# A change to a kernel

A Trainium2 kernel in raw Bass. Each change is traced through the code before it is run; then its result is given, and at the end why.

## The inputs

The reference program's inputs, by name, type and shape:

~~~text
x: float32 [6250, 128]
src: int32 [206250]
dst: int32 [206250]
edge_type_9: int32 [206250]
L0_gnn_W_msg: float32 [128, 128]
L0_gnn_b_msg: float32 [128]
L0_gnn_edge_embed: float32 [9, 128]
L0_gnn_W_ih: float32 [384, 128]
L0_gnn_W_hh: float32 [384, 128]
L0_gnn_b_ih: float32 [384]
L0_gnn_b_hh: float32 [384]
L1_gnn_fc_weight: float32 [128, 128]
L1_gnn_attn: float32 [1, 1, 128]
L1_gnn_eps: float32 [1]
~~~

## The kernel

This version passes the check below. Parts that the changes do not touch are left out, as marked.

~~~python
from contextlib import ExitStack, contextmanager
import concourse.bass as bass
from concourse import mybir
F32 = mybir.dt.float32
F32R = mybir.dt.float32r
F16 = mybir.dt.float16
BF16 = mybir.dt.bfloat16
I32 = mybir.dt.int32
I16 = mybir.dt.int16
ALU = mybir.AluOpType
ACT = mybir.ActivationFunctionType
AX = mybir.AxisListType
RMAX = bass.bass_isa.ReduceOp.max
P = 128
# ... lines 15 to 22 left out
NODES = P
QUAD = 4
W = 6
CG = P // W
ROWS = CG * W
GB = ROWS // CG
# ... lines 29 to 35 left out
PIECE_B = 4
PIECE = 512
# ... lines 38 to 40 left out
def graph_layers(nc, x, src, dst, edge_type, W_msg, b_msg, edge_embed, W_ih, W_hh, b_ih, b_hh,
                 fc_weight, attn, eps, out):
    N, D = x.shape
    E = src.shape[0]
    NT = edge_embed.shape[0]
# ... lines 46 to 48 left out
    QN = QUAD * NODES
    NQ = -(-N // QN)
    NTL = NQ * QUAD
    SPANS = -(-N // P)
    NPAD = NTL * NODES
# ... lines 54 to 57 left out
    CT = GC * GROUP
    CGN = CT // CG
    NBK = -(-CT // ROWS)
    CTX = NBK * P
# ... lines 62 to 68 stand in the diff
    YW = 2 * D
    GW = YW + NT + (YW + NT) % 2
# ... lines 71 to 79 stand in the diff
    column_of = nc.dram_tensor("column_of", [1, P * KW], I32).ap()
    edge_of = nc.dram_tensor("edge_of", [1, P * KW], I32).ap()
    first_row = nc.dram_tensor("first_row", [1, P * KW], F32).ap()
# ... lines 83 to 89 stand in the diff
            return ctx.enter_context(nc.sbuf_tensor(name, shape, dt))
        def psum(name, shape, dt, ctx):
            return ctx.enter_context(nc.psum_tensor(name, shape, dt))
        def sem(name):
            return whole.enter_context(nc.semaphore(name))
        sums = sb("sums", [P, NPAD], F32)
# ... lines 96 to 100 left out
        ident = sb("ident", [P, P], F32)
        ident_b = sb("ident_b", [P, P], BF16)
        wT = sb("wT", [P, 8, D], F32)
        table = sb("table", [NT, D], F32)
# ... lines 105 to 112 left out
        moments = sb("moments", [NODES, NTL, 2], F32)
# ... lines 114 to 125 stand in the diff
            with eng.Fori(0, bodies) as k:
# ... lines 127 to 138 left out
        y_parts = sb("y_parts", [P, HI, YW], F32R, layer0)
# ... lines 140 to 146 left out
        with ExitStack() as ph:
            tiles_i = sb("tiles_i", [P, 3, NBK, P], I32, ph)
            dst_t = sb("dst_t", [P, TILES], F32, ph)
# ... lines 150 to 162 stand in the diff
            row_i = sb("row_i", [P, 2], I32, ph)
# ... lines 164 to 166 left out
            base_f = sb("base_f", [P, NBK], F32, ph)
# ... lines 168 to 174 left out
            bmsg = sb("bmsg", [NT, D], F32, ph)
# ... lines 176 to 193 left out
            x_ps = w_ps[:].rearrange("p (u i) f -> p u (i f)", u=2)
# ... lines 195 to 201 stand in the diff
            stage_in = [sem(f"stage_in{i}") for i in range(2)]
            weights_in = sem("weights_in")
            small_in = sem("small_in")
            iota_done = sem("iota_done")
# ... lines 206 to 213 stand in the diff
            pads_done = sem("pads_done")
            base_done = sem("base_done")
# ... lines 216 to 221 stand in the diff
            dst_done = sem("dst_done")
            turned = sem("turned0")
            turned_out = sem("turned_out")
            hi_cut = sem("hi_cut")
            lo_cut = sem("lo_cut")
# ... lines 227 to 234 left out
            skip_p, skip_l = (GE - rem) // GROUP, (GE - rem) % GROUP
# ... lines 236 to 241 stand in the diff
                return k * PIECE_B, min((k + 1) * PIECE_B, HI)
            with nc.Block() as block:
                @block.sync
                def _(sp):
                    sp.wait_ge(tiles_set, 1)
# ... lines 247 to 257 stand in the diff
                    at, p0 = full * GE, skip_p
# ... lines 259 to 262 left out
                        at, p0 = at + GROUP - skip_l, p0 + 1
# ... lines 264 to 277 stand in the diff
                    if br:
                        sp.dma_start(dst_left[bf * ROWS:CT, :], left_f[0:br, bf, :]).then_inc(left_out, 16)
                    sp.wait_ge(dst_done, 1)
                    sp.dma_start(dst_left[CT:TILES, :].rearrange("t e -> (t e)").rearrange("(g p j) -> p g j", p=P,
                                                                                       j=GROUP),
# ... lines 283 to 301 stand in the diff
                                       pattern=[[-CG, GB], [0, CG]], channel_multiplier=1).then_inc(heads_done, 1)
                    pool.affine_select(out=spread_of[:], in_=spread_of[:], compare_op=ALU.not_equal, fill=1.0,
                                       base=0, pattern=[[-CG, GB], [-1, CG], [0, W]], channel_multiplier=1
                                       ).then_inc(heads_done, 1)
                    pool.iota(iota_i[:], pattern=[[1, P]], base=0, channel_multiplier=0).then_inc(iota_done, 1)
# ... lines 307 to 314 stand in the diff
                def _(act):
# ... lines 316 to 322 left out
                    act.dma_start(table[:], edge_embed).then_inc(small_in, 16)
# ... lines 324 to 329 left out
                    def copy_table(j):
                        act.wait_ge(turned, j + 1)
                        whole_banks = NBK // 4
                        rest = NBK % 4 * ROWS
                        if rest:
                            act.copy(tab[:, j, whole_banks * 4 * ROWS:NBK * ROWS], t_ps[:, whole_banks, 0:rest])
                        act.copy(tab[:, j, 0:whole_banks * 4 * ROWS].rearrange("p (b c) -> p b c", b=whole_banks),
                                 t_ps[:, 0:whole_banks, 0:4 * ROWS]).then_inc(turned_out, 1)
                    def copy_x(k):
# ... lines 339 to 363 stand in the diff
                        for b in range(NBK):
                            t = pe.transpose(in_banks(b), what[:, b, :], ident[0:ROWS, 0:ROWS])
                        t.then_inc(turned, 1)
                    pe.wait_ge(weights_in, 64)
                    pe.wait_ge(select_done, 1)
                    for i in range(8):
                        pe.transpose(w_ps[:, i, :], raw[:, i, :], ident[:]).then_inc(w_turned, 1)
# ... lines 371 to 377 left out
                    pe.wait_ge(low_done, 1)
                    turn(low_f)
                    pe.wait_ge(base_done, 4)
                    for g in range(GB):
                        mm = pe.matmul(small_ps[0:ROWS, 256 + g * NBK:256 + (g + 1) * NBK],
                                       spread_of[0:ROWS, g, :, :].rearrange("p t d -> p (t d)"),
                                       from_head[0:ROWS, :], start=True, stop=True)
# ... lines 385 to 429 stand in the diff
                    dve.memset(tab[:, :, CT:], 0.0)
                    dve.memset(ones[:], 1.0)
# ... lines 432 to 455 stand in the diff
                    dve.tensor_tensor(heads[0:ROWS, :, :],
                                      base_f[0:ROWS, :].unsqueeze(2).to_broadcast([ROWS, NBK, GB]),
# ... lines 458 to 465 left out
                    dve.tensor_scalar(row_i[:, 1:2], row_i[:, 0:1], 43.0, None, ALU.mult).then_inc(rows_set, 1)
# ... lines 467 to 470 left out
                    dve.scalar_tensor_tensor(out=row_f[:, 1:2], in0=row_i[:, 1:2], scalar=-float(W),
# ... lines 472 to 484 stand in the diff
                                      ).then_inc(coding, 1)
                    dve.tensor_scalar(good, near, float(W), None, ALU.is_lt).then_inc(coding, 1)
                    dve.wait_ge(coding, 6)
                    dve.scalar_tensor_tensor(out=good, in0=near, scalar=0.0, in1=good, op0=ALU.is_ge, op1=ALU.mult
                                             ).then_inc(coding, 1)
                    dve.wait_ge(coding, 7)
                    dve.scalar_tensor_tensor(out=good, in0=away, scalar=float(P), in1=good, op0=ALU.is_lt,
                                             op1=ALU.mult).then_inc(coding, 1)
                    dve.wait_ge(coding, 8)
# ... lines 494 to 515 left out
                    dve.wait_ge(coding, 10)
# ... lines 517 to 519 left out
                    dve.tensor_tensor(far[:], far[:], dst_t[:, last], ALU.add).then_inc(prep, 1)
                    dve.wait_ge(prep, 2)
                    dve.wait_ge(ext_done, 3)
# ... lines 523 to 530 stand in the diff
# ... lines 531 to 533 left out
                    dve.tensor_single_scalar(win_i[:], span_i[:], 7, ALU.arith_shift_right).then_inc(prep, 1)
                    dve.wait_ge(prep, 6)
                    dve.tensor_scalar(nwin[:], win_i[:], 1.0, None, ALU.add).then_inc(prep, 1)
                    dve.wait_ge(prep, 7)
                    dve.tensor_tensor_scan(upto[:], unit[:], nwin[:], 0.0, ALU.mult, ALU.add).then_inc(prep, 1)
# ... lines 539 to 549 left out
# ... lines 550 to 555 stand in the diff
                    dve.tensor_copy(last_past[:], past[:, :, NG - 1])
# ... lines 557 to 568 stand in the diff
                    dve.wait_ge(prep, 19)
                    dve.scalar_tensor_tensor(out=first_k[:], in0=of_k[:, 2, :], scalar=float(P), in1=of_k[:, 1, :],
                                             op0=ALU.mult, op1=ALU.add).then_inc(prep, 1)
# ... lines 572 to 576 left out
                    dve.tensor_scalar(first_k[:], first_k[:], float(N - 1), None, ALU.min).then_inc(tables_done, 1)
                    dve.wait_ge(tables_done, 3)
                    dve.tensor_copy(first_ki[:], first_k[:]).then_inc(prep, 1)
# ... lines 580 to 586 stand in the diff
            cols_sb = sb("cols", [P, 2, HI, ROWS], F32R, ph)
# ... lines 588 to 605 left out
            zeroed0 = sem("zeroed0")
# ... lines 607 to 616 left out
# ... lines 617 to 627 stand in the diff
            dl_done = sem("dl_done0")
# ... lines 629 to 655 left out
            with nc.Block() as block:
                @block.sync
                def _(sp):
# ... lines 659 to 668 stand in the diff
# ... lines 669 to 671 left out
                    with every_left(sp) as k:
                        at_body = sp.snap(body, min_val=0, max_val=P * KW - 1)
                        col = column(sp, at_body)
# ... lines 675 to 687 stand in the diff
                        sp.dma_start(first_now[:], first_row[:, bass.ds(at_body, 1)].to_broadcast([P, 1])
# ... lines 689 to 695 left out
                def _(pool):
                    pool.wait_ge(left_out, 16 * (2 + (CT % ROWS > 0)))
# ... lines 698 to 710 stand in the diff
# ... lines 711 to 713 left out
                def _(dve):
# ... lines 715 to 725 left out
                    def base_of(g):
                        return dve.value_load(base_i[:].rearrange("o b g -> o (b g)")[:, bass.ds(g, 1)],
                                              min_val=0, max_val=N - 1)
                    def begin_body(j, now_at):
# ... lines 730 to 743 stand in the diff
                            type_now[:, c * CHUNK:(c + 1) * CHUNK].unsqueeze(2).to_broadcast([P, CHUNK, NT]),
                            iota_f[:, 0:NT].unsqueeze(1).to_broadcast([P, CHUNK, NT]), ALU.is_equal)
# ... lines 746 to 750 left out
                        if c == NC - 1:
                            dve.wait_ge(hot_done, NC * j + NC + 1)
                            dve.sem_inc(body_taken, 1)
# ... lines 754 to 764 left out
                    def make_pair(k, first, p=None, r=None):
                        for h in range(2):
# ... lines 767 to 773 stand in the diff
# ... lines 774 to 800 left out
# ... lines 801 to 807 stand in the diff
                                place_of(g - 1, 1 - h)
                    dve.sem_inc(added, 1)
                    dve.sem_inc(body_added, 1)
                    dve.sem_inc(body_taken, 1)
                    dve.sem_inc(hot_done, 1)
                    dve.memset(body_s[:], 0.0).then_inc(zeroed0, 1)
# ... lines 814 to 879 left out
                def _(pe):
# ... lines 881 to 946 left out
# ... lines 947 to 956 stand in the diff
                    ready(CGN - 1)
                    apply(CGN - 1, 1, 0, HI)
# ... lines 959 to 967 left out
        nodes = sb("nodes", [NODES, NTL, D], F32)
        work = sb("work", [P, WIDE], F32)
        with ExitStack() as ph:
# ... lines 971 to 979 left out
            x_ps = psum("x_ps1", [P, 2, QN], F32, ph)
# ... lines 981 to 1015 left out
                    def turn_x(q):
                        i = sum(q0 <= q for q0, q1 in loads) - 1
                        pe.wait_ge(nodes_in[i], 16 * (1 + (i == len(loads) - 1 and fr > 0)))
                        if (q + 1) * QUAD > ft:
                            pe.wait_ge(nodes_set, 1)
                        if q >= 2:
                            pe.wait_ge(xt_copied, q - 1)
                        for i in range(QUAD):
                            t = pe.transpose(x_ps[:, q % 2, i * NODES:(i + 1) * NODES],
                                             nodes[:, q * QUAD + i, :], ident[:])
                        t.then_inc(xt_done, 1)
# ... lines 1027 to 1062 left out
                    def copy_x(q):
                        act.wait_ge(xt_done, q + 1)
                        act.copy(work[:, cols_of(q)], x_ps[:, q % 2, :]).then_inc(xt_copied, 1)
# ... lines 1066 to 1131 left out
        proj = work[0:NODES, 0:NTL * D].rearrange("p (t f) -> p t f", f=D)
        with ExitStack() as ph:
# ... lines 1134 to 1147 left out
            f_copied = sem("f_copied")
# ... lines 1149 to 1156 stand in the diff
                def _(dve):
                    for q in range(NQ + 2):
# ... lines 1159 to 1228 left out
                def _(sp):
                    sp.dma_start(dst_f[:], dst_rows).then_inc(d_in, 16)
                    def store_quad(h, b):
# ... lines 1232 to 1243 stand in the diff
            whot = sb("whot", [P, NS, STEP, P], F32, ph)
# ... lines 1245 to 1286 left out
            dl_done = sem("dl_done1")
            whot_done = sem("whot_done")
# ... lines 1289 to 1295 stand in the diff
            near_added = sem("near_added")
# ... lines 1297 to 1300 left out
            with nc.Block() as block:
                @block.sync
                def _(sp):
                    def load_first(k):
                        sp.dma_start(first_t[:], first_row[:, bass.ds(k, 1)].to_broadcast([P, 1])).then_inc(first_in, 16)
# ... lines 1306 to 1328 left out
                    sp.wait_ge(parts_out, 16 * NQ)
                    for h in range(2):
# ... lines 1331 to 1341 stand in the diff
                        col_next, edges_next = column(sp, k + 1), edges_at(sp, k + 1)
# ... lines 1343 to 1357 stand in the diff
                        sp.wait_ge(win_in[h], bodies * 16 + 16)
# ... lines 1359 to 1374 stand in the diff
# ... lines 1375 to 1377 left out
                def _(dve):
# ... lines 1379 to 1390 left out
                    def score(c, n):
                        dve.wait_ge(l_done, n + 3)
                        for i in range(STEP):
                            mm = dve.tensor_tensor_reduce(l_s[:, i, :], l_s[:, i, :], a_all[:], 1.0, 0.0,
# ... lines 1395 to 1441 left out
                    with every_body(dve) as k:
                        for c in range(NS):
# ... lines 1444 to 1447 left out
                            for i in range(STEP):
                                mm = dve.tensor_tensor_reduce(pr_s[:, i, :], el[:, i, :], er[:, i, :], 1.0, 0.0,
                                                              ALU.mult, ALU.add, q_s[:, c, i:i + 1])
                            mm.then_inc(q_done, 1)
# ... lines 1452 to 1454 left out
# ... lines 1455 to 1461 stand in the diff
                            dve.wait_ge(q_done, n + 1)
                            dve.tensor_tensor(er, el, er, ALU.add).then_inc(s_done, 1)
# ... lines 1464 to 1700 left out
~~~

## The check

Each version is built for the chip and then run in the instruction-level simulator with its race detector on. The run must end, and the outputs must be finite and agree with the reference within bounds. A version can fail by a data race, a semaphore race, a deadlock, NaN or inf, wrong values, a read of memory that it has not written, or a refusal by the build. The simulator fills memory that was never written with NaN and refuses most reads of bytes that still belong to an earlier tile. The race detector takes semaphore waits and drains, with what follows from them, as order. Queue order serves between TensorE's matmuls and transposes, except in the row-tile case below; on another engine it does not order a compute instruction's write after an earlier compute instruction's read, whatever the distance. It also counts as data races, when nothing orders them, two engines on one PSUM bank and 32-partition quadrant, reads included; two matmuls from different row tiles of one tiling mode into one bank and quadrant; and two Pool instructions in which different Q7 cores both read or both write the same 16 partitions, the cores being counted from each operand's start partition. A wait on an engine's compute instruction covers its earlier compute instructions. Most reads of SBUF or PSUM bytes last written under another tensor's name are refused, padding included.

## Change 1, to the kernel above

~~~diff
--- before.py
+++ after.py
@@ -62,7 +62,8 @@
     LO = P - NT
     HI = -(-N // LO)
     HW = HI * W
-    xf, xr = N // LO, N % LO
+    xf, xr = N // HI, N % HI
+    LOX = xf + (xr > 0)
     PIECES = -(-HI // PIECE_B)
     HALF_P = PIECES // 2
     HALF_B = HALF_P * PIECE_B
@@ -71,9 +72,9 @@
     GE = P * GROUP
     WIDE = max(NPAD, NTL * D)
     assert CT == CGN * CG and CGN % 2 == 0 and BESIDE % PER_ROUND == 0 and (2 * CG) % RING == 0 and (2 * CG) % CB == 0
-    assert N + P <= NPAD + 1 and HW <= 512 and GW <= 512 and NBK <= 12 and HALF_B <= xf
+    assert N + P <= NPAD + 1 and HW <= 512 and GW <= 512 and NBK <= 12 and HALF_B <= xr and LOX <= LO
     assert 4 * CTX <= NPAD and NPAD % PIECE == 0 and E >= GE and 7 * QUAD < N // NODES and CT * P <= E - E % GE
-    assert N * 2203 < 2 ** 24 and all(n * 2203 >> 18 == n // LO for n in range(N))
+    assert (N + 1) * 2473 < 2 ** 24 and all((n + 1) * 2473 >> 17 == n // HI for n in range(N))
     rows = nc.dram_tensor("rows", [NPAD, 2 * D], F32).ap()
     parts = nc.dram_tensor("parts", [NPAD, 3 * D], BF16).ap()
     first_of = nc.dram_tensor("first_of", [1, P * KW], I32).ap()
@@ -83,7 +84,7 @@
     dst_rows = nc.dram_tensor("dst_rows", [P, TILES], F32).ap()
     NBT = -(-TILES // P)
     dst_row = nc.dram_tensor("dst_row", [1, NBT * P * P], I16).ap()
-    y_rows = nc.dram_tensor("y_rows", [N, YW], F32).ap()
+    y_rows = nc.dram_tensor("y_rows", [LOX * HI, YW], F32).ap()
     dst_left = nc.dram_tensor("dst_left", [TILES, P], F32).ap()
     with ExitStack() as whole:
         def sb(name, shape, dt, ctx=whole):
@@ -114,12 +115,13 @@
         rstd = sb("rstd", [NODES, NTL], F32)
         dl = sb("dl", [P, GROUP], F32)
         idx = sb("idx", [P, NC, CHUNK], I32)
-        chunk_begun = sem("chunk_begun")
+        begun = sem("begun")
         scaled = sem("scaled")
         y_out = sem("y_out")
         left_out = sem("left_out")
         dst_out = sem("dst_out")
         tables_out = sem("tables_out")
+        types_in = sem("types_in")
         @contextmanager
         def every_body(eng):
             bodies = eng.value_load(bodies_i[0:1, 0:1], min_val=1, max_val=MAXB)
@@ -150,13 +152,15 @@
             coded = sb("coded", [P, max(4 * CTX, 2 * KW * NG)], F32, ph)
             stage = sb("stage", [P, HI, D], F32, ph)
             x_t = sb("x_t", [P, 2, PIECE_B * P], F32, ph)
-            sel = sb("sel", [NT, P], F32, ph)
+            y_t = sb("y_t", [P, 2, PIECE_B * P], F32, ph)
+            t_parts = sb("t_parts", [NT, YW], F32R, ph)
             def wide(where, i):
                 return where[0:ROWS, i * CTX:(i + 1) * CTX].rearrange("p (b e) -> p b e", e=P)
             scaled_i, high_i = wide(coded, 0).bitcast(I32), wide(coded, 1).bitcast(I32)
             low_f, near = wide(coded, 2), wide(coded, 3)
+            rest_f = wide(coded, 0)
             code_0, away, good, code = (wide(sums, i) for i in range(4))
-            kind_f, left_f = wide(coded, 0), wide(sums, 0)
+            kind_f, left_f = wide(coded, 1), wide(sums, 0)
             dst_i = sb("dst_i", [P, TILES], I32, ph)
             iota_i = sb("iota_i", [P, P], I32, ph)
             codes_i = sb("codes_i", [P, HW], I32, ph)
@@ -195,7 +199,7 @@
             y_ps = psum("y_ps", [P, 2, PIECE_B, D], F32, ph)
             small_ps = psum("small_ps", [P, 512], F32, ph)
             tiles_set = sem("tiles_set")
-            tiles_in = sem("tiles_in")
+            tiles_in = [sem(f"tiles_in{j}") for j in range(3)]
             targets_in = sem("targets_in")
             rows_set = sem("rows_set")
             stage_set = sem("stage_set")
@@ -206,8 +210,10 @@
             zeroed = sem("zeroed")
             select_done = sem("select_done")
             heads_done = sem("heads_done")
-            sel_done = sem("sel_done")
-            table_done = sem("table_done")
+            t_done = sem("t_done")
+            t_cut = sem("t_cut")
+            yt_made = sem("yt_made")
+            yt_copied = sem("yt_copied")
             x_turned = sem("x_turned")
             x_copied = sem("x_copied")
             y_made = sem("y_made")
@@ -216,6 +222,7 @@
             head_summed = sem("head_summed")
             coding = sem("coding")
             low_done = sem("low_done")
+            nearing = sem("nearing")
             code_done = sem("code_done")
             kind_done = sem("kind_done")
             left_done = sem("left_done")
@@ -236,6 +243,7 @@
             n_edge_dmas = 1 + (skip_l > 0) + (skip_p + (skip_l > 0) < P)
             bf, br = CT // ROWS, CT % ROWS
             half_b = [(0, HALF_B), (HALF_B, HI)]
+            CODE_AT, KIND_AT = 2, 4
             def in_banks(b):
                 return t_ps[:, b // 4, b % 4 * ROWS:(b % 4 + 1) * ROWS]
             def blocks_of(k):
@@ -247,11 +255,22 @@
                     for j, edges in ((1, dst), (0, src), (2, edge_type)):
                         sp.dma_start(tiles_i[0:ROWS, j, 0:bf, :],
                                      edges[0:bf * ROWS * P].rearrange("(b p e) -> p b e", p=ROWS, e=P)
-                                     ).then_inc(tiles_in, 16)
+                                     ).then_inc(tiles_in[j], 16)
                         if br:
                             sp.dma_start(tiles_i[0:br, j, bf, :],
                                          edges[bf * ROWS * P:CT * P].rearrange("(p e) -> p e", e=P)
-                                         ).then_inc(tiles_in, 16)
+                                         ).then_inc(tiles_in[j], 16)
+                    def load_x(i):
+                        b0, b1 = half_b[i]
+                        sp.dma_start(stage[0:xf, b0:b1, :],
+                                     x[0:xf * HI, :].rearrange("(p b) f -> p b f", b=HI)[:, b0:b1, :]
+                                     ).then_inc(stage_in[i], 16)
+                        if xr:
+                            sp.dma_start(stage[xf:xf + 1, b0:min(b1, xr), :],
+                                         x[xf * HI + b0:xf * HI + min(b1, xr), :].rearrange("(p b) f -> p b f", p=1)
+                                         ).then_inc(stage_in[i], 16)
+                    sp.wait_ge(stage_set, 1)
+                    load_x(0)
                     sp.wait_ge(pads_done, 1)
                     sp.dma_start(dst_i[:, 0:full * GROUP].rearrange("p (g j) -> p g j", j=GROUP),
                                  dst[0:full * GE].rearrange("(g p j) -> p g j", p=P, j=GROUP)).then_inc(targets_in, 16)
@@ -264,14 +283,10 @@
                     if p0 < P:
                         sp.dma_start(dst_i[p0:P, full * GROUP:TILES], dst[at:E].rearrange("(p j) -> p j", j=GROUP)
                                      ).then_inc(targets_in, 16)
-                    sp.wait_ge(stage_set, 2)
-                    for i, (b0, b1) in enumerate(half_b):
-                        bm = min(b1, xf)
-                        sp.dma_start(stage[0:LO, b0:bm, :],
-                                     x[b0 * LO:bm * LO, :].rearrange("(b p) f -> p b f", p=LO)
-                                     ).then_inc(stage_in[i], 16)
-                    if xr:
-                        sp.dma_start(stage[0:xr, xf, :], x[xf * LO:N, :]).then_inc(stage_in[1], 16)
+                    load_x(1)
+                    sp.wait_ge(t_done, 2)
+                    sp.dma_start(y_parts[LO:P, :, :].bitcast(F32),
+                                 t_parts[:].bitcast(F32).unsqueeze(1).to_broadcast([NT, HI, YW])).then_inc(types_in, 16)
                     sp.wait_ge(left_done, 1)
                     sp.dma_start(dst_left[0:bf * ROWS, :].rearrange("(b p) e -> p b e", p=ROWS),
                                  left_f[:, 0:bf, :]).then_inc(left_out, 16)
@@ -283,19 +298,16 @@
                                  dst_t[:, CT:TILES].rearrange("p (g j) -> p g j", j=GROUP)).then_inc(left_out, 16)
                     sp.dma_start(dst_rows, dst_t[:]).then_inc(dst_out, 16)
                     sp.wait_ge(lo_cut, HALF_P)
-                    sp.dma_start(y_rows[0:HALF_B * LO, :].rearrange("(b p) f -> p b f", p=LO),
-                                 y_parts[0:LO, 0:HALF_B, :].bitcast(F32)).then_inc(y_out, 16)
+                    sp.dma_start(y_rows.rearrange("(p b) f -> p b f", b=HI)[:, 0:HALF_B, :],
+                                 y_parts[0:LOX, 0:HALF_B, :].bitcast(F32)).then_inc(y_out, 16)
                 @block.gpsimd
                 def _(pool):
-                    pool.memset(stage[:, HI - 1, :], 0.0).then_inc(stage_set, 1)
+                    pool.memset(stage[96:P, :, :], 0.0).then_inc(stage_set, 1)
                     pool.wait_ge(stage_set, 1)
-                    pool.memset(stage[96:P, 0:HI - 1, :], 0.0).then_inc(stage_set, 1)
-                    pool.wait_ge(stage_set, 2)
                     pool.memset(ident[:], 0.0).then_inc(zeroed, 1)
                     pool.memset(head_of[:], 0.0).then_inc(zeroed, 1)
                     pool.memset(spread_of[:], 0.0).then_inc(zeroed, 1)
-                    pool.memset(sel[:], 0.0).then_inc(zeroed, 1)
-                    pool.wait_ge(zeroed, 4)
+                    pool.wait_ge(zeroed, 3)
                     pool.affine_select(out=ident[:], in_=ident[:], compare_op=ALU.not_equal, fill=1.0, base=0,
                                        pattern=[[-1, P]], channel_multiplier=1).then_inc(select_done, 1)
                     pool.affine_select(out=head_of[:], in_=head_of[:], compare_op=ALU.not_equal, fill=1.0, base=0,
@@ -307,8 +319,6 @@
                     pool.iota(codes_i[:], pattern=[[1, HW]], base=1, channel_multiplier=0).then_inc(iota_done, 1)
                     pool.iota(row_i[:, 0:1], pattern=[[1, 1]], base=0, channel_multiplier=1).then_inc(iota_done, 1)
                     pool.iota(k_i[:], pattern=[[1, KW]], base=0, channel_multiplier=KW).then_inc(iota_done, 1)
-                    pool.affine_select(out=sel[:], in_=sel[:], compare_op=ALU.not_equal, fill=1.0, base=LO,
-                                       pattern=[[-1, P]], channel_multiplier=1).then_inc(sel_done, 1)
                     pool.wait_ge(ext_done, 5)
                     pool.partition_all_reduce(ext_all[:], ext[:], P, RMAX).then_inc(ext_reduced, 1)
                 @block.scalar
@@ -339,25 +349,35 @@
                         b0, b1 = blocks_of(k)
                         act.wait_ge(x_turned, k + 1)
                         if k >= 2:
+                            act.wait_ge(yt_made, k - 1)
+                        act.copy(x_t[:, k % 2, 0:(b1 - b0) * P], x_ps[:, k % 2, 0:(b1 - b0) * P]).then_inc(x_copied, 1)
+                    def copy_yt(k):
+                        b0, b1 = blocks_of(k)
+                        act.wait_ge(yt_made, k + 1)
+                        if k >= 2:
                             act.wait_ge(y_made, k - 1)
-                        act.copy(x_t[:, k % 2, 0:(b1 - b0) * P], x_ps[:, k % 2, 0:(b1 - b0) * P]).then_inc(x_copied, 1)
+                        act.copy(y_t[:, k % 2, 0:(b1 - b0) * P], x_ps[:, k % 2, 0:(b1 - b0) * P]).then_inc(yt_copied, 1)
                     def cut_high(k):
                         b0, b1 = blocks_of(k)
                         act.wait_ge(y_made, k + 1)
-                        act.copy(y_parts[:, b0:b1, 0:D], y_ps[:, k % 2, 0:b1 - b0, :]).then_inc(hi_cut, 1)
+                        act.copy(y_parts[0:LO, b0:b1, 0:D], y_ps[0:LO, k % 2, 0:b1 - b0, :]).then_inc(hi_cut, 1)
                     act.wait_ge(w_turned, 8)
                     act.copy(wT[:, 0:4, :], w_ps[:, 0:4, :]).then_inc(w_copied, 1)
                     act.copy(wT[:, 4:8, :], w_ps[:, 4:8, :]).then_inc(w_copied, 1)
+                    act.wait_ge(coding, 2)
+                    act.copy(low_f, high_i).then_inc(low_done, 1)
                     copy_table(0)
-                    copy_x(0)
-                    copy_x(1)
-                    cut_high(0)
-                    cut_high(1)
-                    copy_table(1)
-                    copy_table(2)
-                    for k in range(2, PIECES):
-                        copy_x(k)
-                        cut_high(k)
+                    for k in range(PIECES + 2):
+                        if k < PIECES:
+                            copy_x(k)
+                        if 1 <= k <= PIECES:
+                            copy_yt(k - 1)
+                        if k >= 2:
+                            cut_high(k - 2)
+                        if k == CODE_AT:
+                            copy_table(1)
+                        if k == KIND_AT:
+                            copy_table(2)
                 @block.tensor
                 def _(pe):
                     def turn(what):
@@ -385,45 +405,48 @@
                     mm.then_inc(head_summed, 1)
                     def turn_x(k):
                         b0, b1 = blocks_of(k)
-                        pe.wait_ge(stage_in[int(k >= HALF_P)], 16 * (1 + (k >= HALF_P and xr > 0)))
+                        pe.wait_ge(stage_in[int(k >= HALF_P)], 16 * (1 + (xr > 0)))
                         if k >= 2:
-                            pe.wait_ge(x_copied, k - 1)
+                            pe.wait_ge(yt_copied, k - 1)
                         for b in range(b0, b1):
                             t = pe.transpose(x_ps[:, k % 2, (b - b0) * P:(b - b0 + 1) * P], stage[:, b, :], ident[:])
                         t.then_inc(x_turned, 1)
+                    def make_yt(k):
+                        b0, b1 = blocks_of(k)
+                        pe.wait_ge(x_copied, k + 1)
+                        pe.matmul(x_ps[:, k % 2, 0:(b1 - b0) * P], wT[:, 0, :], x_t[:, k % 2, 0:(b1 - b0) * P],
+                                  start=True, stop=True).then_inc(yt_made, 1)
                     def make_y(k):
                         b0, b1 = blocks_of(k)
-                        pe.wait_ge(x_copied, k + 1)
+                        pe.wait_ge(yt_copied, k + 1)
                         if k >= 2:
                             pe.wait_ge(lo_cut, k - 1)
                         for i in range(b1 - b0):
-                            pe.matmul(y_ps[:, k % 2, i, :], x_t[:, k % 2, i * P:(i + 1) * P], wT[:, 0, :],
-                                      start=True, stop=False)
-                            mm = pe.matmul(y_ps[:, k % 2, i, :], sel[:], table[:], start=False, stop=True)
-                        mm.then_inc(y_made, 1)
+                            t = pe.transpose(y_ps[:, k % 2, i, :], y_t[:, k % 2, i * P:(i + 1) * P], ident[:])
+                        t.then_inc(y_made, 1)
                     pe.wait_ge(w_copied, 2)
-                    turn_x(0)
-                    turn_x(1)
-                    pe.wait_ge(sel_done, 1)
-                    pe.wait_ge(table_done, 1)
-                    make_y(0)
-                    make_y(1)
-                    pe.wait_ge(code_done, 1)
-                    pe.wait_ge(turned_out, 1)
-                    turn(code)
-                    pe.wait_ge(kind_done, 1)
-                    pe.wait_ge(turned_out, 2)
-                    turn(kind_f)
-                    for k in range(2, PIECES):
-                        turn_x(k)
-                        make_y(k)
+                    for k in range(PIECES + 2):
+                        if k < PIECES:
+                            turn_x(k)
+                        if 1 <= k <= PIECES:
+                            make_yt(k - 1)
+                        if k >= 2:
+                            make_y(k - 2)
+                        if k == CODE_AT:
+                            pe.wait_ge(code_done, 1)
+                            pe.wait_ge(turned_out, 1)
+                            turn(code)
+                        if k == KIND_AT:
+                            pe.wait_ge(kind_done, 1)
+                            pe.wait_ge(turned_out, 2)
+                            turn(kind_f)
                 @block.vector
                 def _(dve):
                     def cut_low(k):
                         b0, b1 = blocks_of(k)
                         dve.wait_ge(hi_cut, k + 1)
-                        dve.tensor_tensor(y_parts[:, b0:b1, D:YW], y_ps[:, k % 2, 0:b1 - b0, :],
-                                          y_parts[:, b0:b1, 0:D].bitcast(F32), ALU.subtract).then_inc(lo_cut, 1)
+                        dve.tensor_tensor(y_parts[0:LO, b0:b1, D:YW], y_ps[0:LO, k % 2, 0:b1 - b0, :],
+                                          y_parts[0:LO, b0:b1, 0:D].bitcast(F32), ALU.subtract).then_inc(lo_cut, 1)
                     last = slice(full * GROUP, TILES)
                     dve.memset(tiles_i[:, :, NBK - 1, :], 0).then_inc(tiles_set, 1)
                     dve.memset(dst_i[:, last], -1).then_inc(pads_done, 1)
@@ -432,24 +455,28 @@
                     dve.memset(unit[:], 1.0)
                     dve.memset(step[:], 0.0)
                     dve.memset(ext[:], 0.0).then_inc(ext_done, 1)
-                    dve.wait_ge(tiles_in, 16 * 3 * (1 + (br > 0)))
+                    whole_tile = 16 * (1 + (br > 0))
                     dst_w = tiles_i[0:ROWS, 1, :, :]
                     src_w = tiles_i[0:ROWS, 0, :, :]
                     shape = [ROWS, NBK, P]
+                    dve.wait_ge(tiles_in[1], whole_tile)
                     dve.tensor_copy(base_f[0:ROWS, :], dst_w[:, :, 0]).then_inc(base_done, 1)
                     dve.wait_ge(base_done, 1)
-                    dve.tensor_scalar(scaled_i, src_w, 2203.0, None, ALU.mult).then_inc(coding, 1)
+                    dve.tensor_tensor(near, dst_w, base_f[0:ROWS, :].unsqueeze(2).to_broadcast(shape), ALU.subtract
+                                      ).then_inc(nearing, 1)
+                    dve.wait_ge(tiles_in[0], whole_tile)
+                    dve.tensor_scalar(scaled_i, src_w, 1.0, 2473.0, ALU.add, ALU.mult).then_inc(coding, 1)
                     dve.wait_ge(coding, 1)
-                    dve.tensor_single_scalar(high_i, scaled_i, 18, ALU.arith_shift_right).then_inc(coding, 1)
+                    dve.tensor_single_scalar(high_i, scaled_i, 17, ALU.arith_shift_right).then_inc(coding, 1)
                     dve.wait_ge(coding, 2)
-                    dve.scalar_tensor_tensor(out=low_f, in0=high_i, scalar=-float(LO), in1=src_w,
-                                             op0=ALU.mult, op1=ALU.add).then_inc(low_done, 1)
-                    dve.tensor_tensor(near, dst_w, base_f[0:ROWS, :].unsqueeze(2).to_broadcast(shape), ALU.subtract
-                                      ).then_inc(coding, 1)
+                    dve.scalar_tensor_tensor(out=rest_f, in0=high_i, scalar=-float(HI), in1=src_w,
+                                             op0=ALU.mult, op1=ALU.add).then_inc(coding, 1)
+                    dve.wait_ge(low_done, 1)
+                    dve.wait_ge(tiles_in[2], whole_tile)
                     dve.tensor_scalar(kind_f, tiles_i[0:ROWS, 2, :, :], 0.0, float(NT - 1), ALU.max, ALU.min
                                       ).then_inc(kind_done, 1)
                     dve.wait_ge(small_in, 96)
-                    dve.tensor_tensor(table[:], table[:], bmsg[:], ALU.add).then_inc(table_done, 1)
+                    dve.tensor_tensor(table[:], table[:], bmsg[:], ALU.add).then_inc(t_done, 1)
                     dve.tensor_tensor(brz[:], bih[:, 0:2], bhh[:, 0:2], ALU.add)
                     dve.tensor_scalar(c_x[:], c_x[:], 2.0, None, ALU.add)
                     dve.wait_ge(heads_done, 2)
@@ -472,13 +499,19 @@
                                              in1=row_f[:, 0:1], op0=ALU.mult, op1=ALU.add).then_inc(rows_set, 1)
                     dve.wait_ge(select_done, 1)
                     dve.tensor_copy(ident_b[:], ident[:])
+                    dve.wait_ge(t_done, 1)
+                    dve.tensor_copy(t_parts[:, 0:D], table[:]).then_inc(t_cut, 1)
+                    dve.wait_ge(t_cut, 1)
+                    dve.tensor_tensor(t_parts[:, D:YW], table[:], t_parts[:, 0:D].bitcast(F32), ALU.subtract
+                                      ).then_inc(t_done, 1)
                     dve.wait_ge(head_summed, 2)
                     dve.tensor_tensor(from_head[0:ROWS, :], base_f[0:ROWS, :], small_ps[0:ROWS, 0:NBK], ALU.subtract
                                       ).then_inc(base_done, 1)
                     dve.tensor_copy(base_i[:].rearrange("o b g -> o (b g)"), small_ps[0:1, 128:128 + NBK * GB]
                                     ).then_inc(base_done, 1)
                     dve.wait_ge(coding, 3)
-                    dve.scalar_tensor_tensor(out=code_0, in0=high_i, scalar=float(W), in1=near,
+                    dve.wait_ge(nearing, 1)
+                    dve.scalar_tensor_tensor(out=code_0, in0=rest_f, scalar=float(W), in1=near,
                                              op0=ALU.mult, op1=ALU.add).then_inc(coding, 1)
                     dve.wait_ge(base_done, 3)
                     dve.tensor_tensor(away, near, from_head[0:ROWS, :].unsqueeze(2).to_broadcast(shape), ALU.add
@@ -523,8 +556,8 @@
                     dve.tensor_reduce(ext[:, full:full + 1], far[:], AX.X, ALU.min).then_inc(ext_done, 1)
                     dve.wait_ge(ext_done, 4)
                     dve.tensor_scalar(ext[:, 0:NG], ext[:, 0:NG], -1.0, None, ALU.mult).then_inc(ext_done, 1)
-                    for k in range(HALF_P):
-                        cut_low(k)
+                    cut_low(0)
+                    cut_low(1)
                     dve.wait_ge(ext_reduced, 1)
                     dve.tensor_scalar(low[:], ext_all[:, 0:NG], -1.0, None, ALU.mult).then_inc(prep, 1)
                     dve.tensor_tensor(span_f[:], ext_all[:, NG:2 * NG], ext_all[:, 0:NG], ALU.add).then_inc(prep, 1)
@@ -550,6 +583,7 @@
                     dve.tensor_tensor(past[:], k_f[:].unsqueeze(2).to_broadcast(by_body),
                                       upto[:].unsqueeze(1).to_broadcast(by_body), ALU.is_ge).then_inc(prep, 1)
                     dve.wait_ge(prep, 12)
+                    cut_low(2)
                     dve.tensor_tensor(trips_i[:], trips_f[:], top[:], ALU.add)
                     dve.scalar_tensor_tensor(out=rest_i[:], in0=top[:], scalar=-float(BESIDE), in1=trips_f[:],
                                              op0=ALU.add, op1=ALU.add)
@@ -557,12 +591,15 @@
                     dve.tensor_reduce(of_k[:, 0, :], past[:], AX.X, ALU.add).then_inc(prep, 1)
                     dve.tensor_tensor(prod[:], past[:], step[:].unsqueeze(1).to_broadcast(by_body), ALU.mult
                                       ).then_inc(prep, 1)
+                    cut_low(3)
                     dve.wait_ge(prep, 14)
                     dve.tensor_tensor(past[:], past[:], nwin[:].unsqueeze(1).to_broadcast(by_body), ALU.mult
                                       ).then_inc(prep, 1)
                     dve.tensor_reduce(of_k[:, 1, :], prod[:], AX.X, ALU.add).then_inc(prep, 1)
+                    cut_low(4)
                     dve.wait_ge(prep, 15)
                     dve.tensor_reduce(of_k[:, 2, :], past[:], AX.X, ALU.add).then_inc(prep, 1)
+                    cut_low(5)
                     dve.wait_ge(prep, 17)
                     dve.tensor_tensor(of_k[:, 2, :], k_f[:], of_k[:, 2, :], ALU.subtract).then_inc(prep, 1)
                     dve.tensor_scalar(of_k[:, 1, :], of_k[:, 1, :], low[:, 0:1], None, ALU.add).then_inc(prep, 1)
@@ -580,7 +617,7 @@
                     dve.wait_ge(prep, 21)
                     dve.scalar_tensor_tensor(out=first_k[:], in0=last_past[:], scalar=FAR, in1=first_k[:],
                                              op0=ALU.mult, op1=ALU.add).then_inc(tables_done, 1)
-                    for k in range(HALF_P, PIECES):
+                    for k in range(6, PIECES):
                         cut_low(k)
         with layer0 as ph:
             got = sb("got0", [P, NC, CHUNK, GW], F32R, ph)
@@ -617,11 +654,7 @@
             body_posted = sem("body_posted")
             types_turned = sem("types_turned")
             types_copied = sem("types_copied")
-            ends_set = sem("ends_set")
-            types_cut = sem("types_cut")
-            at_begun = sem("at_begun")
             body_in = sem("body_in")
-            body_begun = sem("body_begun")
             body_taken = sem("body_taken")
             idx_in = [sem(f"idx_in0_{c}") for c in range(NC)]
             gathered = [sem(f"gathered0_{c}") for c in range(NC)]
@@ -659,10 +692,8 @@
                     for to, table_k in ((first_of, first_ki), (column_of, column_ki), (edge_of, edge_ki),
                                         (first_row, first_k)):
                         sp.dma_start(to.rearrange("o (p w) -> (o p) w", w=KW), table_k[:]).then_inc(tables_out, 16)
-                    sp.dma_start(y_rows[HALF_B * LO:xf * LO, :].rearrange("(b p) f -> p b f", p=LO),
-                                 y_parts[0:LO, HALF_B:xf, :].bitcast(F32)).then_inc(y_out, 16)
-                    if xr:
-                        sp.dma_start(y_rows[xf * LO:N, :], y_parts[0:xr, xf, :].bitcast(F32)).then_inc(y_out, 16)
+                    sp.dma_start(y_rows.rearrange("(p b) f -> p b f", b=HI)[:, HALF_B:HI, :],
+                                 y_parts[0:LOX, HALF_B:HI, :].bitcast(F32)).then_inc(y_out, 16)
                     sp.wait_ge(left_out, 16 * (2 + (CT % ROWS > 0)))
                     sp.wait_ge(dst_out, 16)
                     sp.wait_ge(tables_out, 64)
@@ -675,13 +706,13 @@
                         at_edge = edges_at(sp, at_body)
                         def load_idx(c):
                             sp.wait_ge(summed, NC * k + c + 1)
-                            sp.sem_inc(body_begun, 1)
+                            sp.sem_inc(begun, 1)
                             sp.dma_start(idx[:, c, :], of_body(src, at_edge, c * CHUNK, CHUNK)
                                          ).then_inc(idx_in[c], 16)
                         for c in range(NC - 1):
                             load_idx(c)
                         sp.wait_ge(body_taken, k + 1)
-                        sp.sem_inc(body_begun, 1)
+                        sp.sem_inc(begun, 1)
                         sp.dma_start(dst_now[:], dst_left[bass.ds(col, GROUP), :].rearrange("t e -> (t e)")
                                      .rearrange("(p j) -> p j", j=GROUP)).then_inc(body_in, 16)
                         sp.dma_start(type_in[:], of_body(edge_type, at_edge, 0, GROUP)).then_inc(body_in, 16)
@@ -698,13 +729,13 @@
                     pool.wait_ge(dst_out, 16)
                     for at in range(0, NPAD, PIECE):
                         pool.memset(sums[:, at:at + PIECE], 0.0).then_inc(zeroed0, 1)
-                    pool.memset(got[:, :, :, YW + NT:GW].bitcast(F32), 0.0).then_inc(ends_set, 1)
-                    pool.wait_ge(ends_set, 1)
-                    pool.wait_ge(y_out, 16 * (2 + (xr > 0)))
+                    pool.memset(got[:, :, :, YW + NT:GW].bitcast(F32), 0.0).then_inc(zeroed0, 1)
+                    pool.wait_ge(zeroed0, NPAD // PIECE + 2)
+                    pool.wait_ge(y_out, 32)
                     with every_left(pool) as k:
                         for c in range(NC):
                             pool.wait_ge(idx_in[c], 16 * k + 16)
-                            pool.sem_inc(chunk_begun, 1)
+                            pool.sem_inc(begun, 1)
                             for i in range(CHUNK):
                                 pool.indirect_dma_start(
                                     got[:, c, i, 0:YW].bitcast(F32), None, y_rows,
@@ -730,14 +761,13 @@
                         dve.wait_ge(body_in, 64 * j + 64)
                         dve.wait_ge(hot_done, NC * j + 1)
                         dve.tensor_scalar(type_now[:], type_in[:], 0.0, float(NT - 1), ALU.max, ALU.min
-                                          ).then_inc(types_cut, 1)
+                                          ).then_inc(dl_done, 1)
                         dve.tensor_scalar(dl[:], dst_now[:], first_now[:], None, ALU.subtract).then_inc(dl_done, 1)
-                        dve.sem_inc(body_begun, 1)
+                        dve.sem_inc(begun, 1)
                         dve.reg_mov(now_at, dve.value_load(at_now[0:1, 0:1], min_val=0, max_val=N - 1))
                     def make_hot(j, c):
                         if c == 0:
-                            dve.wait_ge(types_cut, j + 1)
-                            dve.wait_ge(dl_done, j + 1)
+                            dve.wait_ge(dl_done, 2 * j + 2)
                         dve.wait_ge(summed, NC * j + c + NC - 1)
                         dve.tensor_tensor(
                             got[:, c, :, YW:YW + NT],
@@ -767,7 +797,7 @@
                             g = 2 * k + h
                             dve.wait_ge(now_done, g + 1)
                             if not (first and h == 0):
-                                dve.sem_inc(at_begun, 1)
+                                dve.sem_inc(begun, 1)
                             at = None if first else base_of(g - 2)
                             body_before = None
                             for t in range(CG):
@@ -801,7 +831,7 @@
                             if body_before is not None:
                                 dve.wait_ge(body_added, body_before + 3)
                             if g_first_added(k, h):
-                                dve.wait_ge(zeroed0, NPAD // PIECE + 1)
+                                dve.wait_ge(zeroed0, NPAD // PIECE + 2)
                             if not first:
                                 add_group(g - 2, at)
                             if not (first and h == 0):
@@ -947,10 +977,11 @@
                     pe.sem_inc(posted, 2)
                     pe.sem_inc(summed, NC)
                     pe.sem_inc(body_posted, 1)
+                    pe.wait_ge(types_in, 16)
                     count_pair(0, True)
                     for k in range(1, LEAD):
                         count_pair(k, False)
-                    pe.wait_ge(zeroed0, NPAD // PIECE + 1)
+                    pe.wait_ge(zeroed0, NPAD // PIECE + 2)
                     with pe.Fori(0, ROUNDS) as r:
                         for p in range(ROUND):
                             count_pair(ROUND * r + p + LEAD, False, p, r)
@@ -1149,8 +1180,7 @@
             p_done = sem("p_done")
             p_copied = sem("p_copied")
             cut = sem("cut")
-            feat_out = sem("feat_out")
-            proj_out = sem("proj_out")
+            rows_out = sem("rows_out")
             rows_q = rows[0:NTL * NODES, :].rearrange("(t p) f -> p t f", p=NODES)
             with nc.Block() as block:
                 @block.vector
@@ -1232,12 +1262,11 @@
                         q = h * 2 + b
                         t = bass.ds(q * QUAD, QUAD)
                         sp.wait_ge(normed, QUAD * q + QUAD)
-                        sp.dma_start(rows_q[:, t, D:2 * D], nodes[:, t, :]).then_inc(feat_out, 16)
+                        sp.dma_start(rows_q[:, t, D:2 * D], nodes[:, t, :]).then_inc(rows_out, 16)
                         sp.wait_ge(p_copied, q + 3)
-                        sp.dma_start(rows_q[:, t, 0:D], proj[:, t, :]).then_inc(proj_out, 16)
+                        sp.dma_start(rows_q[:, t, 0:D], proj[:, t, :]).then_inc(rows_out, 16)
                     each_quad(sp, store_quad)
-                    sp.wait_ge(feat_out, 16 * NQ)
-                    sp.wait_ge(proj_out, 16 * NQ)
+                    sp.wait_ge(rows_out, 32 * NQ)
         with ExitStack() as ph:
             parts_q = parts[0:NTL * NODES, :].rearrange("(t p) (s f) -> p t s f", p=NODES, s=3)
             got = sb("got1", [P, NS, STEP, 2 * D], F32, ph)
@@ -1289,7 +1318,6 @@
             summed = sem("summed1")
             zeros_set = sem("zeros_set")
             added = sem("added1")
-            body_begun = sem("body_begun1")
             near_done = sem("near_done")
             near_copied = sem("near_copied")
             near_turned = sem("near_turned")
@@ -1331,11 +1359,11 @@
                         load_window(h, at_first)
                     with every_body(sp) as k:
                         sp.wait_ge(less_done, k + 1)
-                        sp.sem_inc(body_begun, 1)
+                        sp.sem_inc(begun, 1)
                         load_first(k + 1)
                         col = column(sp, k)
                         sp.wait_ge(dl_done, k + 1)
-                        sp.sem_inc(body_begun, 1)
+                        sp.sem_inc(begun, 1)
                         sp.dma_start(dl_in[:], dst_rows[:, bass.ds(col, GROUP)]).then_inc(body_in, 16)
                         sp.dma_start(first_dl[:], first_row[:, bass.ds(k, 1)].to_broadcast([P, 1])).then_inc(body_in, 16)
                         sp.dma_start(at_now[0:1, 0:1], first_of[:, bass.ds(k, 1)]).then_inc(body_in, 16)
@@ -1343,15 +1371,15 @@
                         at_next = node_of(sp, k + 1)
                         for h, c in ((0, HALF - 1), (1, NS - 1)):
                             sp.wait_ge(gathered[c], 16 * STEP * k + 16 * STEP)
-                            sp.sem_inc(body_begun, 1)
+                            sp.sem_inc(begun, 1)
                             load_idx(h, edges_next)
                             sp.wait_ge(apart_done, NS * k + c + 1)
-                            sp.sem_inc(body_begun, 1)
+                            sp.sem_inc(begun, 1)
                             load_dst(h, col_next)
                             sp.wait_ge(er_done, NS * k + c + 2)
-                            sp.sem_inc(body_begun, 1)
+                            sp.sem_inc(begun, 1)
                             load_window(h, at_next)
-                        sp.sem_inc(body_begun, 1)
+                        sp.sem_inc(begun, 1)
                     bodies = sp.value_load(bodies_i[0:1, 0:1], min_val=1, max_val=MAXB)
                     sp.wait_ge(first_in, bodies * 16 + 16)
                     for h in range(2):
@@ -1359,16 +1387,16 @@
                     for h in range(2):
                         sp.wait_ge(dst_in[h], bodies * 16 + 16)
                         sp.wait_ge(idx_in[h], bodies * 16 + 16)
-                    sp.sem_inc(body_begun, 1)
+                    sp.sem_inc(begun, 1)
                 @block.gpsimd
                 def _(pool):
                     with every_body(pool) as k:
                         for c in range(NS):
                             if c in (0, HALF):
                                 pool.wait_ge(idx_in[int(c > 0)], 16 * k + 16)
-                                pool.sem_inc(chunk_begun, 1)
+                                pool.sem_inc(begun, 1)
                             pool.wait_ge(summed, NS * k + c + 1)
-                            pool.sem_inc(chunk_begun, 1)
+                            pool.sem_inc(begun, 1)
                             for i in range(STEP):
                                 pool.indirect_dma_start(
                                     got[:, c, i, :], None, rows,
@@ -1455,7 +1483,7 @@
                             if c == LATE:
                                 dve.wait_ge(body_in, 48 * k + 48)
                                 dve.wait_ge(whot_done, n)
-                                dve.sem_inc(body_begun, 1)
+                                dve.sem_inc(begun, 1)
                                 dve.reg_mov(now, dve.value_load(at_now[0:1, 0:1], min_val=0, max_val=N - 1))
                                 dve.tensor_scalar(dl[:], dl_in[:], first_dl[:], None, ALU.subtract
                                                   ).then_inc(dl_done, 1)
~~~

### Trace

1. The diff, in order.
- Constants: node n goes to partition n // HI, block n % HI; LOX, and a new multiplier 2473 with shift 17.
- `y_rows` has LOX * HI rows; `begun` replaces several counters; `types_in` is new.
- `sel` goes; `y_t` and `t_parts` come. `rest_f` is `wide(coded, 0)`, and `kind_f` moves to `wide(coded, 1)`.
- `tiles_in` is split in three; `t_done`, `t_cut`, `yt_made`, `yt_copied`, `nearing` are added.
- SP: `load_x`, types DMA, y stores. Pool: memsets and `sel` removed.
- ACT and PE: a three-stage pipeline over `x_ps` and `y_ps`.
- DVE: coding is rewritten, `t_parts` is made, `cut_low` is spread out.
- Layer 0: `y_out` 32, `zeroed0` +2, `dl_done` doubled, PE waits `types_in`.
- Later phases: `rows_out`, `begun`.

2. Constants. 2^18/2203 puts LO at 119, so NT is 9; 2^17/2473 puts HI at 53. For n = 52, 53 * 2473 = 131069, shifted 0; for n = 53, 133542, shifted 1. Each period loses 3, at most about 357 over 119 periods, less than 2473. The quotient is right. HW is 318, PIECES 14, HALF_P 7, HALF_B 28. N is 6250 by the input list, so xr is 49 and the assert `HALF_B <= xr` holds.

3. Staging. `pool.memset(stage[96:P, :, :], 0.0)` sets `stage_set`, and `load_x(0)` waits for it. Rows 0 to xf-1 are loaded whole, row xf up to block xr; the rest of rows 96 and up stays zero. LOX is near 118, so the partial row lies above 96. `turn_x` waits 16 * 2, the full total of the half. Every stage byte read is written.

4. Pipeline. `x_ps` has one bank per parity. `turn_x(k)` waits `yt_copied` k-1, so `copy_yt(k-2)` has left the bank. `make_yt(k)` waits `x_copied` k+1 before overwriting the same bank. `copy_x(k)` waits `yt_made` k-1 before reusing `x_t`; `copy_yt(k)` waits `y_made` k-1 before reusing `y_t`; `make_y(k)` waits `lo_cut` k-1. `cut_low(k)` waits `hi_cut` k+1, so ACT and DVE do not read one bank together. The banks are held apart. The algebra: `wT.T @ x_t` is y transposed, and the transpose restores y.

5. Can this pipeline deadlock? PE trip 2 ends with `turn(code)`, needing `code_done`, which DVE sets before any `cut_low`. ACT's `copy_table(1)` follows `cut_high(0)`, whose `y_made` 1 precedes `turn(code)`. At trip 4 `make_y(2)` needs `lo_cut` 1; DVE gets there after `hi_cut` 1 and the `ext` work, which needs nothing later from PE. The last trip, k = 15, only runs `make_y(13)` and `cut_high(13)`. DVE's early wait on `low_done` needs ACT to pass `w_turned` 8, then `coding` 2, which DVE has already raised. No cycle.

6. Coding buffers, with DVE order and counts:
- `scaled_i` (slice 0) written, `coding` 1;
- `high_i` (slice 1) written, `coding` 2, then wait 2;
- `rest_f` (slice 0) written from `in0=high_i`, `coding` 3;
- `dve.wait_ge(low_done, 1)`, `dve.wait_ge(tiles_in[2], whole_tile)`;
- `dve.tensor_scalar(kind_f, ...)` writes slice 1, the bytes of `high_i`.

`rest_f` over `scaled_i` is covered: the reader of `scaled_i` raised `coding` to 2 and that is waited for. ACT's read of `high_i` is covered by `low_done`. What covers the read of `high_i` by the `rest_f` instruction? Its increment makes `coding` 3, and `dve.wait_ge(coding, 3)` stands much later, just before `code_0`. `low_done` comes from ACT, which waited only for `coding` 2, before the `rest_f` instruction. `tiles_in[2]` comes from a DMA that SP issued behind `tiles_set` alone. So the read of slice 1 by `rest_f` and the write of slice 1 by `kind_f` have only DVE queue order, which the check does not accept for a write after an earlier read. The old placement was different: `kind_f` lay on `scaled_i`, whose reader was waited for through `coding` 2. This is an unordered pair on every run.

7. Could the two slices be disjoint? `wide(coded, 1)` is columns CTX to 2*CTX for both names, and `high_i` is its bitcast; partitions 0 to ROWS and all NBK blocks coincide. They are the same bytes.

8. `t_parts`. `t_done` 1, `t_cut` and `t_done` 2 order table, high half and low half. The types DMA writes `y_parts[LO:P]`, while the cuts now write `y_parts[0:LO]`; no overlap. PE waits `types_in` before its first use. `t_parts` lives in the first `ph`, which closes while that DMA may still read it. In layer 0 Pool's memset of `got` waits for `left_out` and `dst_out`, not `types_in`. The Trainium skill's DMA page says that completion is not FIFO per issuing engine, so those waits may not cover it. Whether `got` lies over `t_parts` depends on sizes left out; this remains a possible second race.

9. Remaining counters. `zeroed0` totals NPAD // PIECE pieces, plus `body_s` and the `got` ends: +2 at every printed waiter. `dl_done` gets two increments per body, waited at 2*j + 2. `y_out` has two DMAs, 32, after all `lo_cut` it needs. `rows_out` gets 32 per quad and is waited in total. No printed wait reads `begun`. These totals agree with their waits.

10. Forecast. The certain fault is step 6: `kind_f` overwrites `high_i` while the `rest_f` read of it is unwaited, on every schedule. Step 8 is a possible fault of the same kind and later. Values would probably come out right, so a data race report is the expected first failure.

Verdict before the run: it fails with a data race (chance of passing: 8 in 100).

### Result

The version failed with a data race.

~~~text
RaceCondition: Single-core race (core 0)
WRITE(coded) without proper synchronization with prior op READ(coded) which is DVE instruction #12, but this WRITE is only synchronized with DVE instructions through #11.
Prior Instruction I-498 : DVE TensorScalarPtr wait:S[coding]>=2 out=[dt.float32@coded_set:[[5120, 126], [1, 1280]]] in=[dt.int32@coded_set+1280:[[5120, 126], [1, 1280]], -53, dt.int32@tiles_i_set:[[3840, 126], [1, 1280]]] op0=AluOpType.mult reverse0=False op1=AluOpType.add reverse1=False apply_transpose=False is_tensor_scalar_addr=False is_scalar_tensor_tensor=True is_tensor_tensor_scan=False negate_second_output=False  update:S[coding]++1
Current Instruction I-501 : DVE TensorScalarPtr wait:S[tiles_in2]>=32 out=[dt.float32@coded_set+1280:[[5120, 126], [1, 1280]]] in=[dt.int32@tiles_i_set+2560:[[3840, 126], [1, 1280]], 0, 8] op0=AluOpType.max reverse0=False op1=AluOpType.min reverse1=False apply_transpose=False is_tensor_scalar_addr=False is_scalar_tensor_tensor=False is_tensor_tensor_scan=False negate_second_output=False  update:S[kind_done]++1
~~~

## Trying a fix

Step 6 found it: I-498 is the `rest_f` read of `high_i`, DVE #12; I-501 is the `kind_f` write at `coded_set+1280`, covered only through #11. It needs `coding` 3 first. Step 8's `types_in` may need a wait too, and likely PE's `kind_f` read under `past`.

~~~diff
--- before.py
+++ after.py
@@ -298,4 +298,5 @@
                                  dst_t[:, CT:TILES].rearrange("p (g j) -> p g j", j=GROUP)).then_inc(left_out, 16)
                     sp.dma_start(dst_rows, dst_t[:]).then_inc(dst_out, 16)
+                    sp.wait_ge(types_in, 16)
                     sp.wait_ge(lo_cut, HALF_P)
                     sp.dma_start(y_rows.rearrange("(p b) f -> p b f", b=HI)[:, 0:HALF_B, :],
@@ -473,4 +474,5 @@
                                              op0=ALU.mult, op1=ALU.add).then_inc(coding, 1)
                     dve.wait_ge(low_done, 1)
+                    dve.wait_ge(coding, 3)
                     dve.wait_ge(tiles_in[2], whole_tile)
                     dve.tensor_scalar(kind_f, tiles_i[0:ROWS, 2, :, :], 0.0, float(NT - 1), ALU.max, ALU.min
@@ -581,4 +583,5 @@
                     dve.wait_ge(turned, 3)
                     by_body = [P, KW, NG]
+                    dve.wait_ge(turned, 3)
                     dve.tensor_tensor(past[:], k_f[:].unsqueeze(2).to_broadcast(by_body),
                                       upto[:].unsqueeze(1).to_broadcast(by_body), ALU.is_ge).then_inc(prep, 1)
~~~

`coding` 3 is raised by the `rest_f` instruction itself, so `kind_f` follows its read. SP now ends the first block only after the types DMA has read `t_parts`. The wait for `turned` 3 holds `past` behind the last transpose; PE reaches it needing only `lo_cut` 1, which `cut_low(0)` has given. No total changes and no cycle appears. The remaining risk is a second fault in left-out lines that relied on the earlier `cut_low` placement. Chance of passing: 77 in 100.

The patched version passed the check.

The run confirms that the patched version meets no race in the check; it was not run on a chip. `dve.wait_ge(coding, 3)` cures the fault. The wait for `types_in` was tested only with it, so the pass does not show that it is needed. The added wait for `turned` 3 changes nothing: the first context line of its hunk is already `dve.wait_ge(turned, 3)`, ahead of the write of `past`. So the try's guess that PE's read of `kind_f` under `past` needs a further wait is false. "needing only `lo_cut` 1" is false: PE also waits for `code_done`, `kind_done` and `turned_out` 2.

## Why change 1 failed

The deciding rule is the check's, confirmed by the message: on DVE, queue order does not order a write after an earlier read. ACT's `low_done` follows only `coding` 2, so it carries no order for the DVE reader that comes after.

In the passing kernel `kind_f` lay on `scaled_i`, whose reader `dve.wait_ge(coding, 2)` already covered.

On a chip. The harm is unclear and not run. The Trainium skill's VectorE page measures stale data for a read after a write on one engine without a semaphore, which is not this case.

The trace in hindsight. The forecast was right. Steps 6 and 7 decided it and hold: step 6 named the pair and why `low_done` stops at `coding` 2, and step 7 settled the overlap.

The recounts hold: 53 * 2473 is 131069, 54 * 2473 is 133542, and 14 pieces give a last trip of k = 15. `-53` and the bound 8 in the message confirm HI and NT = 9.

Step 5 rests on left-out lines for where `code_done` is raised. Step 8 left the `t_parts` DMA against `got` as a possible second race. The patched version adds a wait for `types_in` on SP, so its pass does not show whether the check would have met that race.

To carry over. When a scratch view is moved to another slice of a shared buffer, list every reader of the slice's old contents, same-engine ones included, and check that each one is covered before the new write: a compute reader by waits or explicit drains, with what follows from them (a wait of the writing engine on the reader's own increment, or on that of a later compute instruction on its engine, will do), and a DMA, as a rule, by a wait on its own increment. A wait on another engine's reader covers this engine only up to the value that the other engine waited for.
